# A change to a kernel

A Trainium2 kernel in raw Bass. Each change is traced through the code before it is run; then its result is given, and at the end why.

## The inputs

From the reference program:

~~~python
kernel_name = 'mk_seq_preln_d2_jaxref_r8_2072d0'
~~~

The reference program's inputs, by name, type and shape:

~~~text
L0_attn_X: float32 [1, 2048, 128]
L0_attn_W_in: float32 [128, 4096]
L0_attn_b_in: float32 [4096]
L0_attn_W_out: float32 [1024, 128]
L0_attn_b_out: float32 [128]
L0_ffn_w_gate: float32 [352, 128]
L0_ffn_w_up: float32 [352, 128]
L0_ffn_w_down: float32 [128, 352]
L1_attn_wq: float32 [1024, 128]
L1_attn_bq: float32 [1024]
L1_attn_wk: float32 [1024, 128]
L1_attn_bk: float32 [1024]
L1_attn_wv: float32 [1024, 128]
L1_attn_bv: float32 [1024]
L1_attn_wo: float32 [128, 1024]
L1_attn_bo: float32 [128]
L1_ffn_w_freq_real: float32 [128, 128]
L1_ffn_w_freq_imag: float32 [128, 128]
L1_ffn_bias: float32 [128]
~~~

## The kernel

This version passes the check below. Parts that the changes do not touch are left out, as marked.

~~~python
import numpy as np
import concourse.bass as bass
from concourse import mybir
from collections import deque
from contextlib import ExitStack
F32 = mybir.dt.float32
F32R = mybir.dt.float32r
BF16 = mybir.dt.bfloat16
ALU = mybir.AluOpType
ACT = mybir.ActivationFunctionType
AX = mybir.AxisListType
P = 128
T = 2048
E = 128
HEADS = 16
DH = 64
TILES = T // P
QB = 512
BLOCKS = T // QB
LN_EPS = 1e-5
PAIRS = HEADS // 2
OFF_K, OFF_Q, OFF_V, OFF_BK, OFF_BQ, OFF_BV = 0, P, 2 * P, 3 * P, 3 * P + 1, 3 * P + 2
PW = 4 * P + 2
OW = E + P + 1
PAIR_TABLE = 2 * P + 4
AUX = 4
INNER = 352
CHUNKS = 4
CHUNK = INNER // CHUNKS
FP4_BLOCK = 16
FP4_MIDDLES = (0.25, 0.75, 1.25, 1.75, 2.5, 3.5, 5.0)
CA_K, CA_Q, CA_V, CA_B, CA_BV = 0, 2 * P, 4 * P, 5 * P, 5 * P + 4
CW = 6 * P + 4
LOG_EXP_SET = "natural_log_exp_and_others"
SQRT_SET = "sqrt_and_others"
def layer_norm(nc, ctx, x, xnT, identity, name):
    xn = ctx.enter_context(nc.sbuf_tensor(f"{name}_xn", [P, TILES, E], F32))
    stats = ctx.enter_context(nc.sbuf_tensor(f"{name}_stats", [P, TILES, 6], F32))
    moments = ctx.enter_context(nc.sbuf_tensor(f"{name}_moments", [P, TILES, 2], F32))
    std = ctx.enter_context(nc.sbuf_tensor(f"{name}_std", [P, TILES], F32))
    rstd = ctx.enter_context(nc.sbuf_tensor(f"{name}_rstd", [P, TILES], F32))
    eps = ctx.enter_context(nc.sbuf_tensor(f"{name}_eps", [P, 1], F32))
    if xnT is not None:
        flipped = ctx.enter_context(nc.psum_tensor(f"{name}_flipped", [P, 2, QB], F32))
    have_stats = ctx.enter_context(nc.semaphore(f"{name}_have_stats"))
    have_moments = ctx.enter_context(nc.semaphore(f"{name}_have_moments"))
    have_std = ctx.enter_context(nc.semaphore(f"{name}_have_std"))
    have_rstd = ctx.enter_context(nc.semaphore(f"{name}_have_rstd"))
    have_rows = ctx.enter_context(nc.semaphore(f"{name}_have_rows"))
    have_flipped = ctx.enter_context(nc.semaphore(f"{name}_have_flipped"))
    copied = ctx.enter_context(nc.semaphore(f"{name}_copied"))
# ... lines 52 to 67 left out
        def _(act):
            act.wait_ge(have_moments, TILES)
            act.activation(std[:, :], moments[:, :, 1], ACT.Sqrt, bias=eps[:, 0:1]).then_inc(have_std, 1)
            if xnT is not None:
                for b in range(BLOCKS):
                    act.wait_ge(have_flipped, 4 * b + 4)
                    act.activation(xnT[:, b * QB:(b + 1) * QB], flipped[:, b % 2, :], ACT.Copy).then_inc(copied, 1)
        if xnT is not None:
            @block.tensor
            def _(pe):
                for t in range(TILES):
                    b = t // 4
                    if t % 4 == 0 and b >= 2:
                        pe.wait_ge(copied, b - 1)
                    pe.wait_ge(have_rows, t + 1)
                    pe.transpose(flipped[:, b % 2, (t % 4) * P:(t % 4 + 1) * P], xn[:, t, :],
                                 identity[:, :]).then_inc(have_flipped, 1)
    return xn
def distance_attention(nc, ctx, x, xnT, pairs_in, pairs_out, table_in, k_store):
    def sb(name, shape, dt=F32):
        return ctx.enter_context(nc.sbuf_tensor(f"da_{name}", shape, dt))
    def ps(name, shape):
        return ctx.enter_context(nc.psum_tensor(f"da_{name}", shape, F32))
    def sem(name):
        return ctx.enter_context(nc.semaphore(f"da_{name}"))
    EPS = 1e-4
    STEPS = PAIRS * BLOCKS
    UNITS = TILES
    TOTAL = STEPS * UNITS
    RING = 24
    LAG = 19
    BATCH = 16
    PIECE = 4
    SPANS = (4, 4, 8)
# ... lines 102 to 134 left out
    side_free = [sem("side_free0"), sem("side_free1")]
# ... lines 136 to 151 left out
    K_STORES, K_LOADS, Q_MOVES, RDEN_PIECES = 8, 4, 8, 4
    INVERT_AT = (5, 6, 9, 11)
    def ahead():
        pieces = []
        for b in range(BLOCKS):
            pieces += [("K", 0, b), ("NK", 0, b), ("V", 0, b)]
        return pieces + [("Q", 0), ("NQ", 0)]
    def pieces_of(s):
        p, j = divmod(s, BLOCKS)
        found = {}
        if s >= 2:
            found[4], found[11], found[13] = ("D", s - 2), ("G", s - 2), ("O", s - 2)
        if p + 1 < PAIRS:
            found[0], found[2], found[14] = ("K", p + 1, j), ("NK", p + 1, j), ("V", p + 1, j)
        if s + 1 < STEPS:
            found[6], found[9] = ("Q", s + 1), ("NQ", s + 1)
        return found
    side_at = {}
    for piece in ahead():
        side_at[piece] = len(side_at)
    for s in range(STEPS + 2):
        for c in range(UNITS):
            if c in pieces_of(s):
                side_at[pieces_of(s)[c]] = len(side_at)
    def bank_of(piece):
        return side_at[piece] % 2, side_at[piece] // 2
    @block.sync
    def _(sp):
        def load_w(p):
            sp.dma_start(head_w[:, p % 2, :], pairs_in[p]).then_inc(loaded_w[p % 2], 16)
        def load_o(p):
            sp.dma_start(head_o[:, p % 2, :], pairs_out[p]).then_inc(loaded_o[p % 2], 16)
        def wait_used(piece):
            bank, n = bank_of(piece)
            sp.wait_ge(side_free[bank], n + 1)
        def store_k_top(p, b):
            cols = slice(b * QB, (b + 1) * QB)
            sp.wait_ge(k_rounded, p * BLOCKS + b + 1)
            for half in range(2):
                rows = slice(half * DH, (half + 1) * DH)
                for kind in range(2):
                    sp.dma_start(k_store[p % 2, rows, half, kind, cols],
                                 top[rows, :].bitcast(F32)).then_inc(k_stored[b], 16)
        def store_k_rest(p, b):
            cols = slice(b * QB, (b + 1) * QB)
            wait_used(("K", p, b))
            for half in range(2):
                other = slice((1 - half) * DH, (2 - half) * DH)
                sp.dma_start(k_store[p % 2, other, half, 0, cols],
                             rest[half * DH:(half + 1) * DH, :].bitcast(F32)).then_inc(k_stored[b], 16)
        def store_k_aux(p, b):
            cols = slice(b * QB, (b + 1) * QB)
            wait_used(("NK", p, b))
            for half in range(2):
                rows = slice((1 - half) * DH, (1 - half) * DH + AUX)
                sp.dma_start(k_store[p % 2, rows, half, 1, cols],
                             aux[rows, :].bitcast(F32)).then_inc(k_stored[b], 16)
        def load_k(p, b):
            cols = slice(b * QB, (b + 1) * QB)
            sp.wait_ge(k_stored[b], 16 * K_STORES * (p + 1))
            if p >= 1:
                sp.wait_ge(scored, ((p - 1) * BLOCKS + 3) * UNITS + 4 * b + 4)
            sp.dma_start(k_both[:, :, 0, cols].bitcast(F32), k_store[p % 2, :, :, 0, cols]).then_inc(k_loaded[b], 16)
            sp.dma_start(k_both[0:DH + AUX, 0, 1, cols].bitcast(F32),
                         k_store[p % 2, 0:DH + AUX, 0, 1, cols]).then_inc(k_loaded[b], 16)
            sp.dma_start(k_both[0:AUX, 1, 1, cols].bitcast(F32),
                         k_store[p % 2, 0:AUX, 1, 1, cols]).then_inc(k_loaded[b], 16)
            sp.dma_start(k_both[DH:P, 1, 1, cols].bitcast(F32),
                         k_store[p % 2, DH:P, 1, 1, cols]).then_inc(k_loaded[b], 16)
        def move_q_top(s):
            sp.wait_ge(q_rounded, s + 1)
            for half in range(2):
                for to in range(2):
                    sp.dma_start(q_high[to * DH:(to + 1) * DH, s % 2, half, :].bitcast(F32),
                                 top[half * DH:(half + 1) * DH, :].bitcast(F32)).then_inc(q_loaded[s % 2], 16)
        def move_q_rest(s):
            wait_used(("Q", s))
            for half in range(2):
                rows = slice(half * DH, (half + 1) * DH)
                sp.dma_start(q_low[rows, s % 2, half, :].bitcast(F32),
                             rest[rows, :].bitcast(F32)).then_inc(q_loaded[s % 2], 16)
        def move_q_aux(s):
            wait_used(("NQ", s))
            for half in range(2):
                rows = slice((1 - half) * DH, (1 - half) * DH + AUX)
                sp.dma_start(q_low[rows, s % 2, half, :].bitcast(F32),
                             aux[rows, :].bitcast(F32)).then_inc(q_loaded[s % 2], 16)
# ... lines 239 to 278 left out
    def _(pe):
        def claim(piece):
            bank, n = bank_of(piece)
            if n:
                pe.wait_ge(side_free[bank], n)
            return side[:, bank, :], side_full[bank]
        def project(piece, weight, b):
            out, full = claim(piece)
            pe.matmul(out, weight, xnT[:, b * QB:(b + 1) * QB], start=True, stop=True).then_inc(full, 1)
        def project_v(piece, p, b):
            out, full = claim(piece)
            for i in range(4):
                t = 4 * b + i
                last = pe.matmul(out[:, i * P:(i + 1) * P], xnT[:, t * P:(t + 1) * P],
                                 head_w[:, p % 2, OFF_V:OFF_V + P], start=True, stop=True)
            last.then_inc(full, 1)
        def norms(piece, sel, square):
            out, full = claim(piece)
            pe.matmul(out, sel, square[:, :], start=True, stop=True).then_inc(full, 1)
        def total(piece, t):
            out, full = claim(piece)
            pe.wait_ge(summed, (t + 1) * UNITS)
            for half in range(2):
                last = pe.matmul(out[half * DH:(half + 1) * DH, :], ones[:, :],
                                 sums[:, t % 2, half * QB:(half + 1) * QB], start=True, stop=True)
            last.then_inc(full, 1)
        def project_out(piece, t):
            out, full = claim(piece)
            bank, n = bank_of(("G", t))
            pe.wait_ge(side_free[bank], n + 1)
            for i in range(4):
                last = pe.matmul(out[:, i * P:(i + 1) * P], scaled[:, i * P:(i + 1) * P],
                                 head_o[:, t // BLOCKS % 2, 0:E], start=True, stop=True)
            last.then_inc(full, 1)
# ... lines 313 to 355 left out
        def mix(u):
# ... lines 357 to 362 left out
            if j == 0 and c % 4 == 0:
                bank, n = bank_of(("V", p, c // 4))
                pe.wait_ge(side_free[bank], n + 1)
            for half in range(2):
                rows = slice(half * DH, (half + 1) * DH)
# ... lines 368 to 373 left out
        for piece in ahead():
# ... lines 375 to 406 left out
    def _(pool):
# ... lines 408 to 415 left out
        for u in range(TOTAL):
# ... lines 417 to 420 left out
            if c == 1:
                if t >= 2:
                    bank, n = bank_of(("D", t - 2))
                    pool.wait_ge(side_full[bank], n + 1)
                pool.tensor_tensor(total, weights[:, (u - 1) % RING, :], weights[:, u % RING, :],
# ... lines 426 to 430 left out
    def _(dve):
        def bias(p, at):
            return head_w[:, p % 2, at:at + 1]
        def wait_full(piece):
            bank, n = bank_of(piece)
            dve.wait_ge(side_full[bank], n + 1)
            return side[:, bank, :], side_free[bank]
        def keys_high(p, b):
            out, _ = wait_full(("K", p, b))
            if p:
                s = (p - 1) * BLOCKS + b
                dve.wait_ge(q_squared, s + 1)
                dve.wait_ge(q_loaded[s % 2], 16 * Q_MOVES * (s // 2 + 1))
            elif b:
                dve.wait_ge(k_squared, b)
                dve.wait_ge(k_stored[b - 1], 16 * K_STORES)
            dve.tensor_scalar(full[:, :], out, bias(p, OFF_BK), None, ALU.add).then_inc(k_copied, 1)
            dve.tensor_scalar(top[:, :], out, bias(p, OFF_BK), None, ALU.add).then_inc(k_rounded, 1)
        def keys_rest(p, b):
            out, free = wait_full(("K", p, b))
            dve.wait_ge(k_copied, p * BLOCKS + b + 1)
            dve.scalar_tensor_tensor(square[:, :], out, bias(p, OFF_BK), full[:, :], ALU.add,
                                     ALU.mult).then_inc(k_squared, 1)
            dve.wait_ge(k_rounded, p * BLOCKS + b + 1)
            dve.scalar_tensor_tensor(rest[:, :], out, bias(p, OFF_BK), top[:, :].bitcast(F32), ALU.add,
                                     ALU.subtract).then_inc(free, 1)
        def queries_high(s):
            out, _ = wait_full(("Q", s))
            before = s + BLOCKS - 1
            if before < PAIRS * BLOCKS:
                dve.wait_ge(k_squared, before + 1)
                dve.wait_ge(k_stored[before % BLOCKS], 16 * K_STORES * (before // BLOCKS + 1))
            else:
                dve.wait_ge(q_squared, s)
                dve.wait_ge(q_loaded[(s - 1) % 2], 16 * Q_MOVES * ((s - 1) // 2 + 1))
            dve.tensor_scalar(full[:, :], out, bias(s // BLOCKS, OFF_BQ), None, ALU.add).then_inc(q_copied, 1)
            dve.tensor_scalar(top[:, :], out, bias(s // BLOCKS, OFF_BQ), None, ALU.add).then_inc(q_rounded, 1)
        def queries_rest(s):
            out, free = wait_full(("Q", s))
            dve.wait_ge(q_copied, s + 1)
            dve.scalar_tensor_tensor(square[:, :], out, bias(s // BLOCKS, OFF_BQ), full[:, :], ALU.add,
                                     ALU.mult).then_inc(q_squared, 1)
            dve.wait_ge(q_rounded, s + 1)
            dve.scalar_tensor_tensor(rest[:, :], out, bias(s // BLOCKS, OFF_BQ), top[:, :].bitcast(F32), ALU.add,
                                     ALU.subtract).then_inc(free, 1)
        rounds = 0
        def rank_four(piece, add, keep):
            nonlocal rounds
            rounds += 1
            out, free = wait_full(piece)
            dve.tensor_scalar(square[:, :].bitcast(F32R), out, add, None, ALU.add).then_inc(aux_rounded, 1)
            dve.wait_ge(aux_rounded, rounds)
            dve.scalar_tensor_tensor(aux[:, :], square[:, :], keep, out, ALU.mult,
                                     ALU.add).then_inc(free, 1)
        def value(p, b):
            out, free = wait_full(("V", p, b))
            if p >= 2:
                dve.wait_ge(mixing, ((p - 2) * BLOCKS + 3) * UNITS + 4 * b + 4)
            row = head_w[:, p % 2, OFF_BV:OFF_BV + P].unsqueeze(1).broadcast_to([P, 4, P])
            dve.tensor_tensor(values[:, p % 2, 4 * b:4 * b + 4, :], out.rearrange("p (t d) -> p t d", t=4), row,
                              ALU.add).then_inc(free, 1)
        def clip(g):
            dve.wait_ge(scored, g + 1)
            if g >= RING:
                dve.wait_ge(mixing, g - RING + 1)
                dve.wait_ge(summed, g - RING + 1)
            dve.tensor_scalar(weights[:, g % RING, :], scores[:, g % 2, :], -2.0, 0.0,
                              ALU.mult, ALU.max).then_inc(clipped, 1)
        def denominator(t):
            out, free = wait_full(("D", t))
            if t:
                o_bank, o_n = bank_of(("O", t - 1))
                dve.wait_ge(side_free[o_bank], o_n + 1)
            dve.tensor_scalar(scaled[:, :], out, EPS, None, ALU.add).then_inc(free, 1)
        def invert(t, i):
            if i == 0:
                bank, n = bank_of(("D", t))
                dve.wait_ge(side_free[bank], n + 1)
            cols = slice(i * P, (i + 1) * P)
            dve.reciprocal(scaled[:, cols], scaled[:, cols]).then_inc(rden_done, 1)
        def apply_gate(t):
            dve.wait_ge(rden_done, RDEN_PIECES * (t + 1))
            dve.wait_ge(mixing, (t + 1) * UNITS)
            dve.tensor_tensor(scaled[:, :], mixed[:, t % 2, :], scaled[:, :], ALU.mult).then_inc(scaled_done, 1)
            out, free = wait_full(("G", t))
            dve.wait_ge(scaled_done, t + 1)
            dve.scalar_tensor_tensor(scaled[:, :], out, head_o[:, t // BLOCKS % 2, E + P:E + P + 1], scaled[:, :],
                                     ALU.add, ALU.mult).then_inc(free, 1)
        def add_out(t):
            j = t % BLOCKS
            out, free = wait_full(("O", t))
            rows = x[:, 4 * j:4 * j + 4, :]
            dve.tensor_tensor(rows, rows, out.rearrange("p (t e) -> p t e", t=4), ALU.add).then_inc(free, 1)
# ... lines 524 to 564 left out
def fp4_feed_forward(nc, ctx, x, xn, gate_in, up_in, down_in, identity):
    def sb(name, shape, dt=F32):
        return ctx.enter_context(nc.sbuf_tensor(f"ff_{name}", shape, dt))
    def ps(name, shape):
        return ctx.enter_context(nc.psum_tensor(f"ff_{name}", shape, F32))
    def sem(name):
        return ctx.enter_context(nc.semaphore(f"ff_{name}"))
    PAIRS = TILES // 2
    TURNS_BEFORE = 3 + BLOCKS
# ... lines 574 to 614 left out
    def flat(t):
        return t.rearrange("p a b -> p (a b)")
# ... lines 617 to 621 left out
    FIRST_HIDDEN = len(jobs)
    for i in range(PAIRS):
        jobs.append((P, widest, flat(hidden[:, i % 2, :, :]), flat(hidden_q[:, i % 2, :, :])))
    def source_ready(engine, n):
        if n < FIRST_HIDDEN:
            engine.wait_ge(loaded, 48)
        else:
            engine.wait_ge(hidden_ready, n - FIRST_HIDDEN + 1)
    def blocks(t, parts, slot, width):
        return t[0:parts, slot, 0:width].rearrange("p (b c) -> p b c", c=FP4_BLOCK)
    def spread(t, parts, slot, width):
        n = width // FP4_BLOCK
        return t[0:parts, slot, 0:n].unsqueeze(2).broadcast_to([parts, n, FP4_BLOCK])
    @block.sync
    def _(sp):
        sp.dma_start(gate_w[:, :, :], gate_in.rearrange("(c p) e -> p c e", p=CHUNK)).then_inc(loaded, 16)
        sp.dma_start(up_w[:, :, :], up_in.rearrange("(c p) e -> p c e", p=CHUNK)).then_inc(loaded, 16)
        sp.dma_start(down_w[:, :], down_in).then_inc(loaded, 16)
    @block.vector
    def _(dve):
        steps = 0
        def then(instruction):
            nonlocal steps
            steps += 1
            instruction.then_inc(chain, 1)
            dve.wait_ge(chain, steps)
        def levels(n):
# ... lines 649 to 655 left out
            then(dve.tensor_reduce(sc, source.rearrange("p (b c) -> p b c", c=FP4_BLOCK), AX.X, ALU.max,
                                   apply_absolute_value=True))
            then(dve.tensor_scalar(sc, sc, 1.0 / 6.0, 1e-12, ALU.mult, ALU.max))
            dve.tensor_scalar(half_scale[0:parts, slot, 0:nb], sc, 0.5, None, ALU.mult)
# ... lines 660 to 688 left out
    def _(pool):
        for n, (parts, width, _, result) in enumerate(jobs):
            slot = n % 2
            pool.wait_ge(levelled, n + 1)
            pool.wait_ge(sized, n + 1)
            if n >= FIRST_HIDDEN + 2:
                pool.wait_ge(turned_full, TURNS_BEFORE + n - FIRST_HIDDEN - 1)
            out = level[0:parts, slot, 0:width]
            pool.tensor_tensor(out, out, sign[0:parts, slot, 0:width], ALU.mult).then_inc(signed, 1)
            pool.wait_ge(signed, n + 1)
            pool.tensor_tensor(result.rearrange("p (b c) -> p b c", c=FP4_BLOCK), blocks(level, parts, slot, width),
                               spread(half_scale, parts, slot, width), ALU.mult).then_inc(quantised, 1)
    @block.scalar
    def _(act):
        def magnitudes(n):
            parts, width, source, _ = jobs[n]
            slot = n % 2
            source_ready(act, n)
            if n >= 2:
                act.wait_ge(quantised, n - 1)
                act.wait_ge(levelled, n - 1)
            act.activation(size[0:parts, slot, 0:width], source, ACT.Abs)
            act.activation(sign[0:parts, slot, 0:width], source, ACT.Sign).then_inc(sized, 1)
        def swish(i):
            act.wait_ge(gate_ready, 2 * i + 2)
            if i >= 1:
                act.wait_ge(hidden_ready, i)
            act.activation(silu[:, :, :], gated[:, :, 0:INNER], ACT.Silu).then_inc(silu_ready, 1)
# ... lines 717 to 738 left out
    def _(pe):
        def turn(n, sources, out, parts):
            if n >= 2:
                pe.wait_ge(turned_free, n - 1)
            for i, source in enumerate(sources):
                last = pe.transpose(out(i), source, identity[0:parts, 0:parts])
            last.then_inc(turned_full, 1)
# ... lines 746 to 756 left out
        for i in range(PAIRS + 1):
            if i < PAIRS:
                for t in range(2):
                    if t == 0:
                        pe.wait_ge(turned_free, 3 + i // 2 + 1)
                        if i >= 1:
                            pe.wait_ge(silu_ready, i)
                    rows = x_t[:, (2 * i + t) * P:(2 * i + t + 1) * P]
                    pe.matmul(gated[:, t, 0:INNER], rows, gate_t[:, :], start=True, stop=True).then_inc(gate_ready, 1)
                for t in range(2):
                    if t == 0 and i >= 1:
                        pe.wait_ge(hidden_ready, i)
                    rows = x_t[:, (2 * i + t) * P:(2 * i + t + 1) * P]
                    pe.matmul(upped[:, t, 0:INNER], rows, up_t[:, :], start=True, stop=True).then_inc(up_ready, 1)
            if i >= 1:
                j = i - 1
                pe.wait_ge(quantised, FIRST_HIDDEN + j + 1)
                pe.wait_ge(turned_free, TURNS_BEFORE + j)
                for t in range(2):
                    for c in range(CHUNKS):
                        last = pe.transpose(turned[0:CHUNK, t, c * P:(c + 1) * P],
                                            hidden_q[:, j % 2, t, c * CHUNK:(c + 1) * CHUNK], identity[:, :])
                last.then_inc(turned_full, 1)
                pe.wait_ge(turned_free, TURNS_BEFORE + j + 1)
                if j >= 1:
                    pe.wait_ge(added, j)
                for t in range(2):
                    for c in range(CHUNKS):
                        last = pe.matmul(downed[:, t, 0:E], hidden_t[:, j % 2, t, c * P:(c + 1) * P],
                                         down_t[:, c, :], start=c == 0, stop=c == CHUNKS - 1)
                last.then_inc(down_ready, 1)
def causal_attention(nc, ctx, x, xnT, pairs_in, pairs_out, rotary_in, masks_in, minus_identity, identity):
    def sb(name, shape, dt=F32):
        return ctx.enter_context(nc.sbuf_tensor(f"ca_{name}", shape, dt))
    def ps(name, shape):
        return ctx.enter_context(nc.psum_tensor(f"ca_{name}", shape, F32))
    def sem(name):
        return ctx.enter_context(nc.semaphore(f"ca_{name}"))
    RING = 8
    BANKS = 3
    SLOTS = 4
    LAG = 2
    FINDS = 2
    SIDES = 2
    SCALE = float(DH) ** -0.5
    STEPS = PAIRS * BLOCKS
    TOP_MOVES, REST_MOVES, AUX_MOVES = 4, 2, 2
    head_w = sb("head_w", [P, 2, CW])
    head_o = sb("head_o", [P, 2, E])
    rotary = sb("rotary", [P, 2, T])
    masks = sb("masks", [P, 2 * P], BF16)
    identity_b = sb("identity_b", [P, P], BF16)
    k_both = sb("k_both", [P, 2, 2, 2, T], F32R)
    q_high = sb("q_high", [P, SLOTS, 2, QB], F32R)
    q_low = sb("q_low", [P, SLOTS, 2, QB], F32R)
    values = sb("values", [P, 2, TILES, P])
    weights = sb("weights", [P, RING, 2, QB])
    sums = sb("sums", [P, 2, 2, QB])
    part = sb("part", [P, QB])
    top = sb("top", [P, QB], F32R)
    rest = sb("rest", [P, QB], F32R)
    aux = sb("aux", [8, P], F32R)
    outputs = sb("outputs", [P, 2, QB])
    maxima = sb("maxima", [P, 2, 2, 4, BLOCKS])
    highest = sb("highest", [P, 2, 2, 4])
    ones = sb("ones", [P, DH])
    zeros = sb("zeros", [P, 1])
    scores = ps("scores", [P, BANKS, QB])
    mixed = ps("mixed", [P, QB])
    found = ps("found", [P, FINDS, QB])
    side = ps("side", [P, SIDES, QB])
    loaded = sem("loaded")
    loaded_w = [sem("loaded_w0"), sem("loaded_w1")]
    loaded_o = [sem("loaded_o0"), sem("loaded_o1")]
    zeroed = sem("zeroed")
    primed = sem("primed")
    cast = sem("cast")
    score_full = sem("score_full")
    weighed = sem("weighed")
    mixing = sem("mixing")
    summed = sem("summed")
    copied = sem("copied")
    side_full = [sem(f"side_full{i}") for i in range(SIDES)]
    side_free = [sem(f"side_free{i}") for i in range(SIDES)]
    found_full = sem("found_full")
    found_free = sem("found_free")
# ... lines 843 to 853 left out
    TOTAL = first[STEPS]
# ... lines 855 to 857 left out
    def groups(t):
        j = t % BLOCKS
        return [(h, i, at, min(4, 4 * j + i + 1 - at)) for i in range(4) for at in range(0, 4 * j + i + 1, 4)
                for h in range(2)]
    HEAVY = ("KA", "KB", "QA", "QB", "V")
    PE_COST = {"KA": 1.0, "KB": 1.0, "QA": 1.0, "QB": 1.0, "V": 1.2, "M": 0.4, "X": 0.27, "D": 1.0, "O": 1.2}
    DVE_COST = {"KA": 0.8, "KB": 1.5, "QA": 0.8, "QB": 1.5, "V": 0.8, "M": 0.0, "X": 0.7, "D": 0.0, "O": 0.8}
    HELD = {"KB": 4.5, "QB": 4.5, "M": 0.8, "D": 4.5}
    RATE = 1.62
    AHEAD = {"M": 12.0, "X": 13.0}
    def weight(piece):
        return PE_COST[piece[0]] + DVE_COST[piece[0]]
    def merge(one, other):
        total = [max(1e-9, sum(weight(piece) for piece in stream)) for stream in (one, other)]
        done, at, merged = [0.0, 0.0], [0, 0], []
        while at[0] < len(one) or at[1] < len(other):
            which = 0 if at[1] == len(other) or at[0] < len(one) and done[0] * total[1] <= done[1] * total[0] else 1
            piece = (one, other)[which][at[which]]
            merged.append(piece)
            done[which] += weight(piece)
            at[which] += 1
        return merged
    def prepared():
        pieces = [(kind, 0) for kind in HEAVY]
        for t in range(STEPS):
            more = [(kind, t + 1) for kind in HEAVY] if t + 1 < STEPS else []
            pieces += merge(more, [("X", t, m) for m in range(len(groups(t)))]) + [("M", t)]
        due, latest = [], starts[TOTAL]
        for piece in reversed(pieces):
            latest = min(latest - weight(piece) / RATE, starts[max(0, first[piece[1]] - LAG)] - AHEAD.get(piece[0], 17.0))
            due.append(latest)
        return list(zip(pieces, reversed(due)))
    def arranged():
        rotations, searches, program = deque(), deque(), []
        for piece, due in prepared():
            (rotations if piece[0] in HEAVY else searches).append((piece, due))
        now, vector, finds, banks = 0.0, 0.0, deque([0.0] * FINDS), deque([0.0] * SIDES)
        moved = {}
        def put(piece):
            nonlocal now, vector
            kind = piece[0]
            now = max(now, (finds if kind == "X" else banks).popleft())
            now += PE_COST[kind]
            if DVE_COST[kind]:
                vector = max(vector, now + 0.2) + DVE_COST[kind]
            until = max(vector if DVE_COST[kind] else now, now) + HELD.get(kind, 0.2)
            (finds if kind == "X" else banks).append(until)
            if kind == "QB":
                moved[piece[1]] = until + 3.0
            program.append(("P", piece))
        def prepare(t):
            while rotations and rotations[0][0][1] <= t:
                put(rotations.popleft()[0])
            while searches and searches[0][0][1] <= t:
                put(searches.popleft()[0])
        prepare(0)
        program += [("S", g) for g in range(LAG)]
        later = deque()
        for g in range(TOTAL + 8):
            for atom in ("A", "S"):
                h = g if atom == "A" else g + LAG
                if h < TOTAL:
                    if atom == "S" and where(h)[3] == 0:
                        prepare(step_of[h])
                    program.append((atom, h))
                    now += 0.1 + (spans[h] - 0.1) / 2
                    if atom == "A" and h + 1 == first[step_of[h] + 1]:
                        later += [(g + 4, ("D", step_of[h])), (g + 6, ("O", step_of[h]))]
                main = starts[min(g, TOTAL)]
                if later and later[0][0] <= g and banks[0] <= now:
                    put(later.popleft()[1])
                elif rotations and rotations[0][1] <= main and banks[0] <= now:
                    piece = rotations[0][0]
                    if piece[0][0] != "Q" or piece[1] < SLOTS or g >= first[piece[1] - SLOTS + 1] - LAG:
                        put(rotations.popleft()[0])
                for _ in range(2):
                    if not searches or searches[0][1] > main:
                        break
                    piece = searches[0][0]
                    if moved.get(piece[1], 1e9) > now or (finds if piece[0] == "X" else banks)[0] > now:
                        break
                    if piece[0] == "M" and finds[-1] + 0.4 > now:
                        break
                    put(searches.popleft()[0])
        for _, piece in later:
            put(piece)
        assert not rotations and not searches
        return program
    def where(g):
        t = step_of[g]
        u = g - first[t]
        p, j = divmod(t, BLOCKS)
        return t, p, j, u, max(0, u - 4 * j) * P
    def needed(atom, what, piece):
        if atom == "A":
            return False
        if atom == "S":
            return where(what)[3] == 0 and piece[1] <= step_of[what] and piece[0] in ("KB", "QB", "M")
        if next_in_bank(piece) == what or what[0] == "O" and piece == ("D", what[1]):
            return True
        return what[0] == "X" and what[2] == 0 and piece in (("KB", what[1]), ("QB", what[1]))
    program = arranged()
    side_at, found_at = {}, {}
    for atom, piece in program:
        if atom == "P" and piece[0] == "X":
            found_at[piece] = len(found_at)
        elif atom == "P":
            side_at[piece] = len(side_at)
    in_banks = list(side_at)
    def bank_of(piece):
        return side_at[piece] % SIDES, side_at[piece] // SIDES
    def next_in_bank(piece):
        n = side_at.get(piece, len(in_banks)) + SIDES
        return in_banks[n] if n < len(in_banks) else None
    @block.sync
    def _(sp):
        def load_w(p):
            sp.dma_start(head_w[:, p % 2, :], pairs_in[p]).then_inc(loaded_w[p % 2], 16)
        def load_o(p):
            sp.dma_start(head_o[:, p % 2, :], pairs_out[p]).then_inc(loaded_o[p % 2], 16)
        def wait_used(piece):
            bank, n = bank_of(piece)
            sp.wait_ge(side_free[bank], n + 1)
        def half(h):
            return slice(h * DH, (h + 1) * DH)
        def move_keys(t):
            p, j = divmod(t, BLOCKS)
            cols = slice(j * QB, (j + 1) * QB)
            sp.wait_ge(rounded, 2 * t + 1)
            for h in range(2):
                for kind in range(2):
                    sp.dma_start(k_both[half(h), p % 2, h, kind, cols].bitcast(F32),
                                 top[half(h), :].bitcast(F32)).then_inc(top_moved[0], 16)
            wait_used(("KB", t))
            for h in range(2):
                sp.dma_start(k_both[half(1 - h), p % 2, h, 0, cols].bitcast(F32),
                             rest[half(h), :].bitcast(F32)).then_inc(rest_moved[0], 16)
        def move_queries(t):
            sp.wait_ge(rounded, 2 * t + 2)
            for h in range(2):
                for to in range(2):
                    sp.dma_start(q_high[half(to), t % SLOTS, h, :].bitcast(F32),
                                 top[half(h), :].bitcast(F32)).then_inc(top_moved[1], 16)
            wait_used(("QB", t))
            for h in range(2):
                sp.dma_start(q_low[half(h), t % SLOTS, h, :].bitcast(F32),
                             rest[half(h), :].bitcast(F32)).then_inc(rest_moved[1], 16)
        def move_maxima(t):
            wait_used(("M", t))
            for h in range(2):
                row = slice((1 - h) * DH, (1 - h) * DH + 1)
                sp.dma_start(q_low[row, t % SLOTS, h, :].rearrange("p (i q) -> p i q", i=4).bitcast(F32),
                             aux[4 * h:4 * h + 4, :].bitcast(F32)).then_inc(aux_moved[t % 2], 16)
# ... lines 1011 to 1017 left out
        for atom, piece in program:
            if atom != "P":
                continue
            kind, t = piece[0:2]
            if kind == "KB":
                move_keys(t)
            elif kind == "QB":
                move_queries(t)
            elif kind == "V" and t % BLOCKS == BLOCKS - 1 and t // BLOCKS + 2 < PAIRS:
                wait_used(("V", t))
                wait_used(("QB", t))
                load_w(t // BLOCKS + 2)
            elif kind == "M":
                move_maxima(t)
            elif kind == "O" and t % BLOCKS == BLOCKS - 1 and t // BLOCKS + 2 < PAIRS:
                wait_used(("O", t))
                load_o(t // BLOCKS + 2)
    @block.tensor
    def _(pe):
        def claim(piece):
            bank, n = bank_of(piece)
            if n:
                pe.wait_ge(side_free[bank], n)
            return side[:, bank, :], side_full[bank]
        def wait_used(piece):
            bank, n = bank_of(piece)
            pe.wait_ge(side_free[bank], n + 1)
        def project(piece, col):
            p, j = divmod(piece[1], BLOCKS)
            out, full = claim(piece)
            pe.matmul(out, head_w[:, p % 2, col:col + P], xnT[:, j * QB:(j + 1) * QB],
                      start=True, stop=True).then_inc(full, 1)
        def project_v(piece):
            p, j = divmod(piece[1], BLOCKS)
            out, full = claim(piece)
            for i in range(4):
                c = 4 * j + i
                last = pe.matmul(out[:, i * P:(i + 1) * P], xnT[:, c * P:(c + 1) * P],
                                 head_w[:, p % 2, CA_V:CA_V + P], start=True, stop=True)
            last.then_inc(full, 1)
        def find_maxima(piece):
# ... lines 1059 to 1070 left out
            last = pe.matmul(out[:, 0:many * P], q_high[:, t % SLOTS, h, i * P:(i + 1) * P],
                             k_both[:, p % 2, h, 0, at * P:(at + many) * P], start=True, stop=not diagonal)
            if diagonal:
                last = pe.matmul(out[:, (many - 1) * P:many * P], identity_b[:, :], masks[:, P:2 * P],
                                 start=False, stop=True)
            last.then_inc(found_full, 1)
        def spread_maxima(piece):
            t = piece[1]
            pe.wait_ge(top_done, t + 1)
            out, full = claim(piece)
            pe.matmul(out[0:8, 0:P], highest[:, t % 2, :, :].rearrange("p h i -> p (h i)"), minus_identity[:, :],
                      start=True, stop=True).then_inc(full, 1)
        def total(piece):
            t = piece[1]
            pe.wait_ge(summed, first[t + 1])
            out, full = claim(piece)
            for h in range(2):
                last = pe.matmul(out[h * DH:(h + 1) * DH, :], ones[:, :], sums[:, t % 2, h, :],
                                 start=True, stop=True)
            last.then_inc(full, 1)
        def project_out(piece):
            t = piece[1]
            wait_used(("D", t))
            if t % BLOCKS == 0:
                pe.wait_ge(loaded_o[t // BLOCKS % 2], 16 * (t // BLOCKS // 2 + 1))
            out, full = claim(piece)
            for i in range(4):
                last = pe.matmul(out[:, i * P:(i + 1) * P], outputs[:, t % 2, i * P:(i + 1) * P],
                                 head_o[:, t // BLOCKS % 2, :], start=True, stop=True)
            last.then_inc(full, 1)
        def run_piece(piece):
            kind, t = piece[0:2]
            if kind == "KA":
                if t % BLOCKS == 0:
                    pe.wait_ge(loaded_w[t // BLOCKS % 2], 16 * (t // BLOCKS // 2 + 1))
                project(piece, CA_K)
            elif kind == "KB":
                project(piece, CA_K + P)
            elif kind == "QA":
# ... lines 1110 to 1122 left out
        def score(g):
# ... lines 1124 to 1129 left out
            for h in range(2):
                k = 2 * g + h
                if k >= BANKS:
                    pe.wait_ge(weighed, k - BANKS + 1)
                out = scores[:, k % BANKS, :]
                pe.matmul(out[:, c0:QB], k_both[:, p % 2, h, 0, keys], q_high[:, t % SLOTS, h, c0:QB],
                          start=True, stop=False)
                last = pe.matmul(out[:, c0:QB], k_both[:, p % 2, h, 1, keys], q_low[:, t % SLOTS, h, c0:QB],
                                 start=False, stop=u < 4 * j)
                if u >= 4 * j:
                    last = pe.matmul(out[:, c0:c0 + P], identity_b[:, :], masks[:, 0:P], start=False, stop=True)
                last.then_inc(score_full, 1)
        def mix(g):
            t, p, j, u, c0 = where(g)
            pe.wait_ge(weighed, 2 * g + 2)
            if u == 0 and t:
                pe.wait_ge(copied, t)
            if u == 4 * j:
                wait_used(("V", t))
            for h in range(2):
                rows = slice(h * DH, (h + 1) * DH)
                last = pe.matmul(mixed[rows, c0:QB], values[:, p % 2, u, rows], weights[:, g % RING, h, c0:QB],
                                 start=u == 0, stop=u == 4 * j + 3)
            last.then_inc(mixing, 1)
        pe.wait_ge(primed, 1)
        pe.wait_ge(cast, 2)
        pe.wait_ge(loaded, 32)
        for atom, what in program:
            if atom == "A":
                mix(what)
            elif atom == "S":
                score(what)
            else:
                run_piece(what)
    @block.scalar
    def _(act):
        def wait_side(piece):
            bank, n = bank_of(piece)
            act.wait_ge(side_full[bank], n + 1)
            return side[:, bank, :], side_free[bank]
        def weigh(g):
            c0 = where(g)[4]
            if g >= RING:
                act.wait_ge(mixing, g - RING + 1)
                act.wait_ge(summed, g - RING + 1)
            for h in range(2):
                k = 2 * g + h
                act.wait_ge(score_full, k + 1)
                act.activation(weights[:, g % RING, h, c0:QB], scores[:, k % BANKS, c0:QB], ACT.Exp,
                               scale=SCALE).then_inc(weighed, 1)
        def round_keys(t):
            bank = bank_of(("KB", t))[0]
            if t:
                act.wait_ge(top_moved[1], 16 * TOP_MOVES * t)
            act.wait_ge(joined, 2 * t + 1)
            act.activation(top[:, :], side[:, bank, :], ACT.Copy).then_inc(rounded, 1)
        def round_queries(t):
            bank = bank_of(("QB", t))[0]
            act.wait_ge(top_moved[0], 16 * TOP_MOVES * (t + 1))
            act.wait_ge(joined, 2 * t + 2)
            act.activation(top[:, :], side[:, bank, :], ACT.Copy).then_inc(rounded, 1)
        def round_maxima(t):
            out, free = wait_side(("M", t))
            if t:
                act.wait_ge(aux_moved[(t - 1) % 2], 16 * AUX_MOVES * ((t - 1) // 2 + 1))
            act.activation(aux[:, :], out[0:8, 0:P], ACT.Copy).then_inc(free, 1)
        def copy_mixed(t):
            act.wait_ge(mixing, first[t + 1])
            if t >= 2:
                bank, n = bank_of(("O", t - 2))
                act.wait_ge(side_full[bank], n + 1)
            act.activation(outputs[:, t % 2, :], mixed[:, :], ACT.Copy).then_inc(copied, 1)
        def invert(t):
            out, _ = wait_side(("D", t))
            act.activation(out, out, ACT.Ln).then_inc(logged, 1)
            act.wait_ge(logged, t + 1)
            act.activation(out, out, ACT.Exp, scale=-1.0).then_inc(inverted, 1)
        def run_piece(piece):
            kind, t = piece[0:2]
            if kind == "KB":
                round_keys(t)
            elif kind == "QB":
                round_queries(t)
            elif kind == "M":
                round_maxima(t)
            elif kind == "D":
                invert(t)
        act.preload_act_table_set(LOG_EXP_SET)
        act.wait_ge(loaded, 32)
        act.activation(masks[:, :], part[:, 0:2 * P], ACT.Copy).then_inc(cast, 1)
        act.activation(identity_b[:, :], identity[:, :], ACT.Copy).then_inc(cast, 1)
        act.wait_ge(primed, 1)
        open_pieces, scored = deque(), 0
        for atom, what in program:
            while any(needed(atom, what, piece) for _, piece in open_pieces):
                run_piece(open_pieces.popleft()[1])
            if atom == "A":
                if what + 1 == first[step_of[what] + 1]:
                    copy_mixed(step_of[what])
            elif atom == "S":
                weigh(what)
                scored += 1
                while open_pieces and open_pieces[0][0] < scored - 1:
                    run_piece(open_pieces.popleft()[1])
            else:
                open_pieces.append((scored, what))
        for _, piece in open_pieces:
            run_piece(piece)
    @block.gpsimd
    def _(pool):
# ... lines 1240 to 1254 left out
        for g in range(TOTAL):
            t, p, j, u, c0 = where(g)
            total, new = sums[:, t % 2, :, c0:QB], weights[:, g % RING, :, c0:QB]
            if u == 0 and t >= 2:
                bank, n = bank_of(("D", t - 2))
                pool.wait_ge(side_full[bank], n + 1)
            if u == 0 and j:
                continue
            pool.wait_ge(weighed, 2 * g + 2)
            if u == 0:
                pool.tensor_tensor(total, new, zeros[:, :].unsqueeze(1).broadcast_to([P, 2, QB]),
                                   ALU.add).then_inc(summed, 1)
            elif u == 1 and j:
                pool.tensor_tensor(total, weights[:, (g - 1) % RING, :, :], new, ALU.add).then_inc(summed, 2)
            else:
# ... lines 1270 to 1272 left out
    def _(dve):
        def bias(t, at):
            return head_w[:, t // BLOCKS % 2, at:at + 1]
        def wait_side(piece):
            bank, n = bank_of(piece)
            dve.wait_ge(side_full[bank], n + 1)
            return side[:, bank, :], side_free[bank]
        def columns(t, kind):
            j = t % BLOCKS
            return rotary[:, kind, j * QB:(j + 1) * QB]
        def times_cosine(piece, at):
            t = piece[1]
            out, free = wait_side(piece)
            dve.scalar_tensor_tensor(part[:, :], out, bias(t, at), columns(t, 0), ALU.add, ALU.mult).then_inc(free, 1)
        def add_sine(piece, cosine, at, n):
            t = piece[1]
            out, _ = wait_side(piece)
            dve.scalar_tensor_tensor(out, out, bias(t, at), columns(t, 1), ALU.add, ALU.mult).then_inc(swung, 1)
            dve.wait_ge(swung, n)
            bank, k = bank_of(cosine)
            dve.wait_ge(side_free[bank], k + 1)
            dve.tensor_tensor(out, out, part[:, :], ALU.add).then_inc(joined, 1)
            dve.wait_ge(joined, n)
        def low_part(piece, n):
            bank = bank_of(piece)[0]
            dve.wait_ge(rounded, n)
            dve.tensor_tensor(rest[:, :], side[:, bank, :], top[:, :].bitcast(F32),
                              ALU.subtract).then_inc(side_free[bank], 1)
        def value(piece):
            t = piece[1]
            p, j = divmod(t, BLOCKS)
            out, free = wait_side(piece)
            row = head_w[:, p % 2, CA_BV:CA_BV + P].unsqueeze(1).broadcast_to([P, 4, P])
            dve.tensor_tensor(values[:, p % 2, 4 * j:4 * j + 4, :], out.rearrange("p (t d) -> p t d", t=4), row,
                              ALU.add).then_inc(free, 1)
        def maximum(piece):
            t, m = piece[1:]
            h, i, at, many = groups(t)[m]
            n = found_at[piece]
            dve.wait_ge(found_full, n + 1)
            dve.tensor_reduce(maxima[:, t % 2, h, i, at // 4:at // 4 + 1], found[:, n % FINDS, 0:many * P], AX.X,
                              ALU.max).then_inc(found_free, 1)
            if m == len(groups(t)) - 1:
                dve.wait_ge(found_free, n + 1)
                dve.tensor_reduce(highest[:, t % 2, :, :], maxima[:, t % 2, :, :, 0:t % BLOCKS + 1], AX.X,
                                  ALU.max).then_inc(top_done, 1)
                dve.wait_ge(top_done, t + 1)
        def scale_mixed(t):
            bank = bank_of(("D", t))[0]
            dve.wait_ge(inverted, t + 1)
            dve.wait_ge(copied, t + 1)
            dve.tensor_tensor(outputs[:, t % 2, :], side[:, bank, :], outputs[:, t % 2, :],
                              ALU.mult).then_inc(side_free[bank], 1)
        def add_out(t):
            j = t % BLOCKS
            out, free = wait_side(("O", t))
            rows = x[:, 4 * j:4 * j + 4, :]
            dve.tensor_tensor(rows, rows, out.rearrange("p (t e) -> p t e", t=4), ALU.add).then_inc(free, 1)
        def begin(piece):
            kind, t = piece[0:2]
            if kind == "KA":
                times_cosine(piece, CA_B)
            elif kind == "KB":
                add_sine(piece, ("KA", t), CA_B + 1, 2 * t + 1)
            elif kind == "QA":
# ... lines 1338 to 1346 left out
        def end(piece):
            kind, t = piece[0:2]
            if kind == "KB":
                if t:
                    dve.wait_ge(rest_moved[1], 16 * REST_MOVES * t)
                low_part(piece, 2 * t + 1)
            elif kind == "QB":
                dve.wait_ge(rest_moved[0], 16 * REST_MOVES * (t + 1))
                low_part(piece, 2 * t + 2)
            elif kind == "D":
                scale_mixed(t)
        dve.wait_ge(loaded, 32)
        dve.wait_ge(cast, 2)
        open_pieces, scored = deque(), 0
        for atom, what in program:
            while any(needed(atom, what, piece) for _, piece in open_pieces):
                end(open_pieces.popleft()[1])
            if atom == "S":
                scored += 1
                while open_pieces and open_pieces[0][0] < scored - 2:
                    end(open_pieces.popleft()[1])
            elif atom == "P":
                begin(what)
                open_pieces.append((scored, what))
        for _, piece in open_pieces:
            end(piece)
def fourier_feed_forward(nc, ctx, x, xnT, dft_in, freq_in, bias_row, out):
    def sb(name, shape, dt=F32):
        return ctx.enter_context(nc.sbuf_tensor(f"fo_{name}", shape, dt))
    def sem(name):
        return ctx.enter_context(nc.semaphore(f"fo_{name}"))
# ... lines 1378 to 1382 left out
    made = ctx.enter_context(nc.psum_tensor("fo_made", [P, QB], F32))
    product = ctx.enter_context(nc.psum_tensor("fo_product", [P, 2, QB], F32))
# ... lines 1385 to 1388 left out
    def _(sp):
        sp.dma_start(dft[:, :, :], dft_in).then_inc(loaded, 16)
        sp.dma_start(freq[:, :, :], freq_in).then_inc(loaded, 16)
        for b in range(BLOCKS):
            sp.wait_ge(added, b + 1)
            sp.dma_start(out[b * QB:(b + 1) * QB, :].rearrange("(t p) e -> p t e", p=P),
                         result[:, 4 * b:4 * b + 4, :]).then_inc(stored, 16)
        sp.wait_ge(stored, 16 * BLOCKS)
    @block.tensor
    def _(pe):
        pe.wait_ge(loaded, 32)
        pe.matmul(made[:, 0:E], freq[:, 0, :], dft[:, 0, :], start=True, stop=False)
        pe.matmul(made[:, 0:E], freq[:, 1, :], dft[:, 1, :], start=False, stop=True)
        pe.matmul(made[:, E:2 * E], freq[:, 1, :], dft[:, 0, :], start=True, stop=False)
        pe.matmul(made[:, E:2 * E], freq[:, 0, :], dft[:, 2, :], start=False, stop=True).then_inc(first, 1)
        pe.wait_ge(split, 1)
        pe.matmul(made[:, 2 * E:3 * E], parts[:, 0, :], dft[:, 0, :], start=True, stop=False)
        pe.matmul(made[:, 2 * E:3 * E], parts[:, 1, :], dft[:, 2, :], start=False, stop=True).then_inc(second, 1)
        pe.wait_ge(mixer_done, 1)
        for b in range(BLOCKS):
            if b >= 2:
                pe.wait_ge(added, b - 1)
            for i in range(4):
                t = 4 * b + i
                last = pe.matmul(product[:, b % 2, i * P:(i + 1) * P], xnT[:, t * P:(t + 1) * P],
                                 mixer[:, :], start=True, stop=True)
            last.then_inc(multiplied, 1)
    @block.scalar
    def _(act):
        act.wait_ge(first, 1)
        act.activation(parts[:, :, :], made[:, 0:2 * E], ACT.Copy).then_inc(split, 1)
        act.wait_ge(second, 1)
        act.activation(mixer[:, :], made[:, 2 * E:3 * E], ACT.Copy, scale=1.0 / E).then_inc(mixer_done, 1)
    @block.vector
    def _(dve):
        for b in range(BLOCKS):
            tiles = slice(4 * b, 4 * b + 4)
            row = bias_row.unsqueeze(1).broadcast_to([P, 4, E])
            dve.tensor_tensor(result[:, tiles, :], x[:, tiles, :], row, ALU.add).then_inc(biased, 1)
        for b in range(BLOCKS):
            tiles = slice(4 * b, 4 * b + 4)
            dve.wait_ge(multiplied, b + 1)
            dve.wait_ge(biased, b + 1)
            dve.tensor_tensor(result[:, tiles, :], result[:, tiles, :],
                              product[:, b % 2, :].rearrange("p (t e) -> p t e", t=4), ALU.add).then_inc(added, 1)
def run(nc, x_in, pairs_in, pairs_out, pair_table_in, identity_in, rows_in, gate_in, up_in, down_in,
        causal_in, causal_out, rotary_in, masks_in, minus_in, dft_in, freq_in, out):
    with ExitStack() as ctx:
        x = ctx.enter_context(nc.sbuf_tensor("x", [P, TILES, E], F32))
        xnT = ctx.enter_context(nc.sbuf_tensor("xnT", [P, T], F32))
        k_store = nc.dram_tensor("k_store", (2, P, 2, 2, T), F32).ap()
        minus_identity = ctx.enter_context(nc.sbuf_tensor("minus_identity", [P, P], F32))
        identity = ctx.enter_context(nc.sbuf_tensor("identity", [P, P], F32))
        bias_rows = ctx.enter_context(nc.sbuf_tensor("bias_rows", [P, 3, E], F32))
        loaded = ctx.enter_context(nc.semaphore("loaded"))
        stored = ctx.enter_context(nc.semaphore("stored"))
        biased = ctx.enter_context(nc.semaphore("biased"))
        with nc.Block() as block:
            @block.sync
            def _(sp):
                sp.dma_start(x[:, :, :], x_in.rearrange("(t p) e -> p t e", p=P)).then_inc(loaded, 16)
                sp.dma_start(identity[:, :], identity_in).then_inc(loaded, 16)
                sp.dma_start(bias_rows[:, :, :], rows_in).then_inc(loaded, 16)
                sp.dma_start(minus_identity[:, :], minus_in).then_inc(loaded, 16)
                sp.wait_ge(loaded, 64)
        with ExitStack() as stage:
            layer_norm(nc, stage, x, xnT, identity, "ln0")
        def add_row(n):
            with nc.Block() as block:
                @block.vector
                def _(dve):
                    row = bias_rows[:, n, :].unsqueeze(1).broadcast_to([P, TILES, E])
                    dve.tensor_tensor(x[:, :, :], x[:, :, :], row, ALU.add)
# ... lines 1462 to 1476 left out
def kernel(**inputs):
# ... lines 1478 to 1495 left out
    def head_columns(n):
        return a[f"L1_attn_{n}"].reshape(PAIRS, P, -1)
# ... lines 1498 to 1535 left out
    aps = [nc.dram_tensor(k, v.shape, mybir.dt.from_np(v.dtype), kind="ExternalInput").ap() for k, v in arrays.items()]
    out = nc.dram_tensor("out", (T, E), F32, kind="ExternalOutput").ap()
# ... lines 1538 to 1541 left out
~~~

## The check

Each version is built for the chip and then run in the instruction-level simulator with its race detector on. The run must end, and the outputs must be finite and agree with the reference within bounds. A version can fail by a data race, a semaphore race, a deadlock, NaN or inf, wrong values, a read of memory that it has not written, or a refusal by the build. The simulator fills memory that was never written with NaN and refuses most reads of bytes that still belong to an earlier tile.

## Change 1, to the kernel above

~~~diff
--- before.py
+++ after.py
@@ -793,11 +793,11 @@
     def sem(name):
         return ctx.enter_context(nc.semaphore(f"ca_{name}"))
     RING = 8
-    BANKS = 3
+    BANKS = 2
     SLOTS = 4
     LAG = 2
     FINDS = 2
-    SIDES = 2
+    SIDES = 3
     SCALE = float(DH) ** -0.5
     STEPS = PAIRS * BLOCKS
     TOP_MOVES, REST_MOVES, AUX_MOVES = 4, 2, 2
~~~

### Trace

1. The diff, hunk by hunk.
   - `BANKS` 3→2: PSUM `scores`, the slot `k % BANKS`, and the PE wait on `weighed`.
   - `SIDES` 2→3: PSUM `side`, the lists `side_full` and `side_free`, the `banks` deque in `arranged`, and `bank_of` and `next_in_bank`. The last decides when ACT and DVE finish an open piece.

2. Space. Each [P, QB] fp32 row is 2048 B, one bank. Before: scores 3 + mixed 1 + found 2 + side 2 = 8. After: 2 + 1 + 2 + 3 = 8. PSUM has 8 banks per partition, so it fits exactly. Two more semaphores are taken.

3. Can `scores` be overwritten too early?
   - `k = 2 * g + h`; at k=2 (g=1, h=0) PE waits `weighed >= k - BANKS + 1` = 1, the Exp that read slot 0. At k=3 it waits 2; at k=20 it waits 19, the reader of k=18, slot 0.
   - ACT increments `weighed` once per k, in order, after `score_full >= k + 1`. PE and ACT therefore never share a slot, and the last trip follows the same formula. Closed by `pe.wait_ge(weighed, k - BANKS + 1)`.

4. Side bank counts. `bank_of` gives (n % 3, n // 3). `claim` waits `side_free[bank] >= n`, which is one release per earlier user of that bank. KA, QA, V and O are released by DVE, M by ACT, KB, QB and D by DVE. Each piece releases once, so the counts hold for three banks.

5. First pieces. `prepared` starts with `HEAVY` for t=0, and `prepare(0)` puts rotations before searches. The program thus opens KA, KB, QA, QB, V with no "S" between them.
   - With two sides, KB (index 1) shares bank 1 with QB (index 3).
   - With three, KA is bank 0, KB 1, QA 2, QB 0, V 1. `next_in_bank(KB)` becomes V and `next_in_bank(KA)` becomes QB.

6. Does anything besides the side bank depend on that pairing? `top` is a single buffer.
   - ACT `round_keys` writes it, DVE `low_part` reads it for `rest`, SP DMAs read it, and ACT `round_queries` overwrites it.
   - `round_queries(0)` waits `top_moved[0] >= 64` (the four key DMAs) and `joined >= 2`. Neither names `low_part(KB)`; its completion increments only `side_free[1]`. Old order made `joined >= 2` sufficient if `end(KB)` preceded `begin(QB)`.

7. DVE by hand, three sides.
   - begin KA: writes `part`, frees bank 0. begin KB: `joined` = 1. begin QA.
   - At QB, `needed("P", QB, piece)` is true for KA only: the `while any` loop pops from the left until none is needed, so KA ends (a no-op) and KB stays open. begin QB: `joined` = 2.
   - At V, `next_in_bank(KB) == V`, so `end(KB)` runs: waits `rounded >= 1`, then reads `side[:, 1, :]` and `top`.
   
   The `scored - 2` rule cannot end KB sooner, since no "S" has come. With two sides, KB would be ended before begin QB, so its `tensor_tensor` stood ahead of the `joined` increment in the DVE queue, and `add_sine`'s waits followed it.

8. ACT by hand. At V it pops KB: `round_keys(0)` waits `joined >= 1`, writes `top`, `rounded` = 1. Later QB runs `round_queries(0)`.
   - Could SP close the gap? `move_keys(0)` waits `rounded >= 1` and issues the four top DMAs before `wait_used(("KB", 0))`. `top_moved[0]` = 64 therefore carries nothing about `side_free[1]`.
   - Could PE? V's claim waits for `side_free[1]`, yet ACT does nothing for V and QB's rounding waits on no later PE result. Its bank 0 input is ordered through `joined`.
   
   So `low_part(KB, 0)` reading `top` and `round_queries(0)` writing it are unordered. The DMA latency may let the read finish first in time, but no semaphore says so.

9. Remaining places. A stall before that? begin KB waits bank 0's release by KA; QB's claim waits the same release; V's claim waits `end(KB)`, which needs `round_keys(0)`, placed before V on ACT. No cycle is present in this prologue. `rest` keeps its `rest_moved` waits. `part` stays ordered by DVE's wait on `joined` before QA. `find_maxima` and parts of `run_piece` and `score` are left out; the finding does not use them. Whether later timetable choices could stall is not settled by the printed lines.

10. Weighing. The missing order on `top` arises in the first five pieces on every schedule, ahead of any later doubt. The forecast is a data race between DVE's read and ACT's rewrite of `top`.

Verdict before the run: it fails with a data race (chance of passing: 7 in 100).

### Result

The version failed with a data race.

~~~text
RaceCondition: Single-core race (core 0)
WRITE(ca_top) without proper synchronization with prior op READ(ca_top) which is DVE instruction #1554, but this WRITE is only synchronized with DVE instructions through #1553.
Prior Instruction I-22201 : DVE TensorTensor wait:S[ca_rounded]>=1 out=[dt.float32r@ca_rest_set:[[512, 128], [1, 512]]] in=[dt.float32@ca_side_set+512:[[1536, 128], [1, 512]], dt.float32@ca_top_set:[[512, 128], [1, 512]]] op=AluOpType.subtract  update:S[ca_side_free1]++1
Current Instruction I-18869 : ACT Activation wait:S[ca_joined]>=2 out=[dt.float32r@ca_top_set:[[512, 128], [1, 512]]] in=[dt.float32@ca_side_set:[[1536, 128], [1, 512]], 0, 1, 0] func=ActivationFunctionType.Copy  update:S[ca_rounded]++1
~~~

## Trying a fix

Step 8 found it: I-22201 is `low_part` of KB 0 reading `ca_top`, I-18869 `round_queries(0)`, whose `ca_joined` wait reaches only DVE #1553, not #1554. ACT must await KB's release; `round_keys` needs nothing, since QB's bank successor is KB(t + 1) at latest.

~~~diff
--- before.py
+++ after.py
@@ -1187,4 +1187,6 @@
             bank = bank_of(("QB", t))[0]
             act.wait_ge(top_moved[0], 16 * TOP_MOVES * (t + 1))
+            key_bank, n = bank_of(("KB", t))
+            act.wait_ge(side_free[key_bank], n + 1)
             act.wait_ge(joined, 2 * t + 2)
             act.activation(top[:, :], side[:, bank, :], ACT.Copy).then_inc(rounded, 1)
~~~

The release is attached to `low_part` itself, so the rewrite of `top` follows the read. A later release in that bank follows PE's claim, so the count is safe. The risk is a stall: DVE may end KB one "S" after ACT wants QB. But both pop in order, and that "S" on DVE needs no later weighing. Left-out waits or another buffer tied to two sides remain possible. Chance of passing: 83 in 100.

The patched version passed the check.

The run confirms that the added `side_free` wait in `round_queries` orders the rewrite of `top` after `low_part` and stalls nowhere in the check; the patched version was not run on a chip. The patch cures the fault and keeps both changed counts. It gives up the overlap of ACT's query rounding, and of ACT work queued behind it, with a late `end(KB)`. The printed lines show no other place to mend.

## Why change 1 failed

The deciding rule, from the message and the code, is that a rewrite by another engine needs a wait that covers the last read. In the passing kernel `SIDES = 2` gave KB's bank to its next user at QB at the latest, so `needed` put `low_part` before QB's `joined` increment in the DVE queue.

The Trainium skill's overview says engines run in parallel and synchronise only through semaphores. A chip could therefore compute `rest` from the query's `top`; not run.

The trace in hindsight. Steps 7 and 8 decided it, and both hold: the piece order, the late `end(KB)`, and a write released by `joined >= 2` with no wait on `side_free[1]`.

On the timing that step 8 leaves open: `add_sine` ends with `dve.wait_ge(joined, n)`, so the read starts only after the same increment that releases ACT, and the four moves may be done by then.

The `joined` count at QB and QA's release in step 4 rest partly on left-out lines of `begin`. `round_queries` waiting `2 * t + 2` and the message's `ca_joined]>=2` support the count. The pass of the patched version settles step 9's doubt about a stall for that version in the simulator.

To carry over. When the number of rotating banks changes in a kernel whose issue order is derived from bank reuse, check every buffer handed between engines whose reuse may lean on that order. Its overwrite must be ordered after the last reader's completion, not through an increment that merely used to follow that reader.
